# A change to a kernel

A Trainium2 kernel in raw Bass. Each change is traced through the code before it is run; then its result is given, and at the end why.

## The inputs

From the reference program:

~~~python
kernel_name = 'mk_recurrent_d2_jaxref_r8_dc5f8d'
~~~

The reference program's inputs, by name, type and shape:

~~~text
L0_attn_x: float32 [2, 1024, 128]
L0_attn_WQ: float32 [128, 128]
L0_attn_WK: float32 [128, 128]
L0_attn_WV: float32 [128, 128]
L0_attn_WO: float32 [128, 128]
L0_ffn_gate: float32 [128, 8]
L0_ffn_experts_w1: float32 [8, 128, 512]
L0_ffn_experts_w2: float32 [8, 512, 128]
L0_ffn_experts_w3: float32 [8, 128, 512]
L1_attn_W_omega: float32 [128, 128]
L1_attn_b_omega: float32 [128]
L1_attn_log_scale: float32 [128]
L1_attn_ln_gamma: float32 [512]
L1_attn_ln_beta: float32 [512]
L1_attn_W1: float32 [256, 512]
L1_attn_b1: float32 [256]
L1_attn_W2: float32 [128, 256]
L1_attn_b2: float32 [128]
L1_ffn_router_w: float32 [128, 8]
L1_ffn_w0_kernel: float32 [8, 128, 688]
L1_ffn_w1_kernel: float32 [8, 128, 688]
L1_ffn_wo_kernel: float32 [8, 688, 128]
~~~

## The kernel

This version passes the check below. Parts that the changes do not touch are left out, as marked.

~~~python
from contextlib import ExitStack
import numpy as np
import concourse.bass as bass
from concourse import mybir
ALU = mybir.AluOpType
ACT = mybir.ActivationFunctionType
F32 = mybir.dt.float32
BF16 = mybir.dt.bfloat16
I32 = mybir.dt.int32
I16 = mybir.dt.int16
AX_X = mybir.AxisListType.X
P = 128
B, S, D = 2, 1024, 128
T = B * S
NT = T // P
H, DK = 16, 8
HG = 4
NG = B * (H // HG)
QT = S // P
E = 8
# ... lines 21 to 24 left out
KR = 9 * DK
# ... lines 26 to 31 left out
BIG = 3.0e38
EPS = 1e-5
W_META, ID_META = D, D + 1
SCALE = float(DK) ** -0.5
C_ID, C_UP, C_LT, C_SEL, C_K128, C_BLK, C_SLOT, C_DUMP = 0, 128, 256, 384, 392, 408, 448, 576
C_GRP = 608
C_W = 624
TWO_PI = 2.0 * float(np.pi)
CW1 = 6.28125
CW2 = float(np.float32(TWO_PI - CW1))
CW3 = float(np.float32(TWO_PI - CW1 - CW2))
ROUND = 12582912.0
PI_DOWN = 3.1415925
HALF_PI = float(np.float32(np.pi / 2))
def heads_of(j, n):
    if n > 256:
        return (j,)
# ... lines 49 to 115 stand in the diff
    out_t = out.rearrange("b (n p) d -> p (b n) d", p=P)
    qscr = nc.dram_tensor("q_parts", (P, 3, T), BF16, kind="Internal").ap()
    kscr = nc.dram_tensor("k_parts", (P, 3, 3, T), BF16, kind="Internal").ap()
    xs0 = nc.dram_tensor("slots0", (NB0 * P, ROW), F32, kind="Internal").ap()
    dest1 = nc.dram_tensor("dest1", (SLOTS1 + 2 * T, 1), I32, kind="Internal").ap()
    ys = [nc.dram_tensor("results0", (2 * T + NB0 * P, D), F32, kind="Internal").ap(),
          nc.dram_tensor("results1", (2 * T + SLOTS1, D), F32, kind="Internal").ap()]
    with ExitStack() as ctx:
        def sb(name, shape, dt=F32):
            return ctx.enter_context(nc.sbuf_tensor(name, shape, dt))
        def sem(name):
            return ctx.enter_context(nc.semaphore(name))
# ... lines 128 to 142 left out
        rt = sb("rt", [P, 11, NT, E])
        rs = sb("rs", [P, 8, NT])
        sel_b = sb("sel_b", [P, 2, NT, E], BF16)
        cmp = sb("cmp", [P, NB0 * E])
        posn = sb("posn", [P, 2, NT], I32)
        blk_f = sb("blk_f", [P, 4, NB0])
        blk_e = sb("blk_e", [P, NB0], I32)
        gate_sb = sb("gate_sb", [P, 2, 32])
        AW, MW = 101 * 256, 66 * 256
        arena = sb("arena", [P, AW + MW])
        def region(at, words, dt=F32):
# ... lines 154 to 160 stand in the diff
        stacked = region(22784, 1024, BF16).rearrange("p (w t) -> p w t", w=2)
        spread_w = region(23808, HG * KR, BF16).rearrange("p (w j r) -> p w j r", w=2, j=HG)
        V = region(20480, NT * H * 9).rearrange("p (n h d) -> p n h d", n=NT, h=H)
        OT = region(22784, 1024)
        mrow = region(23808, 1024, BF16).rearrange("p (s t) -> p s t", s=2)
# ... lines 166 to 177 stand in the diff
        w2_sb = region(A2 + 8192, 4096)
        o = A2 + 12288
        xb0 = region(o, XB0 * ROW).rearrange("p (s c) -> p s c", s=XB0); o += XB0 * ROW
        yb0 = region(o, YB0 * ROW).rearrange("p (s c) -> p s c", s=YB0); o += YB0 * ROW
        xT0 = region(o, 256).rearrange("p (s c) -> p s c", s=2); o += 256
        sg0 = region(o, 1024).rearrange("p (s c) -> p s c", s=2); o += 1024
        hid0 = region(20480, 1024).rearrange("p (s c) -> p s c", s=2)
        hT0 = region(o, 1024).rearrange("p (s c) -> p s c", s=2)
        assert o + 1024 <= AW + MW
        attnT = region(0, 2048)
        s_sb = region(2048, 2048).rearrange("p (n d) -> p n d", d=D)
# ... lines 189 to 201 left out
        assert 24256 + 1024 <= AW
# ... lines 203 to 206 left out
        dest = region(25792, E * 4, I32)
        sums = shared[:, 0:1024].rearrange("p (a t) -> p a t", a=2)
        vecs = sb("vecs", [P, 16])
        ctxT = region(A2, 8192).rearrange("p (c t) -> p c t", c=4)
        tmpA = region(A2 + 8192, 2048)
        tmpB = region(A2 + 10240, 2048)
        cosT = region(A2 + 12288, 2048)
        sinT = region(A2 + 14336, 2048)
        h1g = region(A2 + 8192, 4096).rearrange("p (o t) -> p o t", o=2)
        banks = ctx.enter_context(nc.psum_tensor("banks", [P, 8, 512], F32))
        psE = banks[:, 0:4, :].rearrange("p (s a) c -> p s (a c)", s=2)
# ... lines 218 to 224 stand in the diff
            aT_ps aT_sb s_ps s_done rows_ready scattered blkpos_ready a_ps a_sb g_ps u_ps
            sg_done hid_done ht_ps ht_done y_ps y_done f_done gated ew_free om_ps om_done
            phi_ready abs_ready trig_done ctx_ready sq_done st_ps wprep cb_ps rb_diag rb_ps
            rb_sb h1_ps h1_pre h1_act h2_ps s1_done out_done dve_chain route_op gates_exp gates_d v_ones
            r_done p2_done mem_set zero_o x2_done wg_ps wg_done el_done sqrt_in sqrt_out
            y1_done disp_ps disp_sb oh_ready dest_in sin_done u1_ps g1_ps hid1_done act1_done gate_zero lt_ps lt_sb"""
        Z = {n: sem(n) for n in names.split()}
        ld_x = [sem(f"ld_x{i}") for i in range(2)]
        qk_store = [sem(f"qk_store{i}") for i in range(B)]
        slot_in = [sem(f"slot_in{i}") for i in range(3)]
        xb_in = [sem(f"xb_in{i}") for i in range(XB0)]
# ... lines 236 to 254 left out
        def _(sp):
            for b in range(B):
                sp.dma_start(x_in[:, QT * b:QT * b + QT, :], x_t[:, QT * b:QT * b + QT, :]).then_inc(ld_x[b], 16)
# ... lines 258 to 262 left out
            sp.dma_start(wo_sb, WO).then_inc(Z["ld_proj"], 16)
            sp.dma_start(region(23808, HG * KR, I16)[0:3 * HG * DK, :], spread_rows[0:3 * HG * DK, :]).then_inc(Z["ld_spread"], 16)
# ... lines 265 to 267 left out
            def store_parts(b):
                cols = slice(b * S, (b + 1) * S)
# ... lines 270 to 273 left out
            def load_group(g):
                b, hq = divmod(g, H // HG)
                slot = g % 3
                if g < 3 or g == H // HG:
                    sp.wait_ge(qk_store[b], 64)
                if g >= 3:
                    sp.wait_ge(Z["e_ready"], EXP_UNITS * (g - 2))
                sp.dma_start(QK[0:KR, slot, :, 1, :],
                             bass.AP(kscr.tensor, HG * hq * KR * T + b * S,
                                     [[T, KR], [KR * T, HG], [1, S]])).then_inc(slot_in[slot], 16)
                for j in range(HG):
                    sp.dma_start(QK[0:KR, slot, j, 0, :],
                                 bass.AP(qscr.tensor, (HG * hq + j) * DK * 3 * T + b * S,
                                         [[T, 3 * DK], [0, 3], [1, S]])).then_inc(slot_in[slot], 16)
# ... lines 288 to 292 left out
            zero_rows = region(0, 12288, I16).rearrange("p (s m t) -> p s m t", s=3, t=S)
            for s in range(3):
                sp.dma_start(zero_rows[KR:TALL, s, :, :],
                             bass.AP(spread_rows.tensor, 3 * HG * DK * 2 * HG * KR, [[0, TALL - KR], [0, 2 * HG], [1, S]])).then_inc(Z["zeros_in"], 16)
            for g in range(NG):
# ... lines 298 to 300 left out
                for j in range(HG):
                    sp.dma_start(QK[TALL:TALL + 3, g % 3, j, 0, :], mrow[32 * j:32 * j + 3, g % 2, :]).then_inc(Z["mrow_in"], 16)
                if 2 <= g + 2 < NG:
# ... lines 304 to 308 left out
                elif g == 2:
                    sp.dma_start(w3_sb.rearrange("p (e i) -> p e i", e=E), w3.rearrange("e h i -> h e i")).then_inc(Z["ld_moe0"], 16)
                elif g == 3:
                    sp.dma_start(w2_sb.rearrange("p (e k h) -> p e k h", e=E, k=4),
                                 w2.rearrange("e (k p) h -> p e k h", p=P)).then_inc(Z["ld_moe0"], 16)
                elif g == 4:
                    sp.dma_start(dest1[0:SLOTS1, :].rearrange("(p j) o -> p (j o)", p=P), ids[:, 2 * NT:4 * NT]).then_inc(Z["pads1_in"], 16)
                elif g == 5:
                    sp.dma_start(ys[1][0:2 * T, :], pad_rows[0:2 * T, 0:D]).then_inc(Z["pads1_in"], 16)
                elif g == 7:
# ... lines 319 to 325 stand in the diff
            sp.dma_start(iota, bass.AP(pos_rows.tensor, 2 * S, [[0, P], [1, 512]])).then_inc(Z["ld_L1"], 16)
            sp.dma_start(WomT_sb, WomT).then_inc(Z["ld_L1"], 16)
            sp.dma_start(W1g, W1T.rearrange("(c p) o -> p c o", p=P)).then_inc(Z["ld_L1"], 16)
            sp.dma_start(W2T_sb, W2T.rearrange("(c p) o -> p c o", p=P)).then_inc(Z["ld_L1"], 16)
            sp.dma_start(b2_sb, bass.AP(b2.tensor, 0, [[0, P], [1, D]])).then_inc(Z["ld_L1"], 16)
            sp.dma_start(vecs[:, 0:1], b_om.rearrange("(p o) -> p o", o=1)).then_inc(Z["ld_L1"], 16)
            sp.dma_start(vecs[:, 1:2], log_scale.rearrange("(p o) -> p o", o=1)).then_inc(Z["ld_L1"], 16)
            sp.dma_start(vecs[:, 2:6], gamma.rearrange("(c p) -> p c", p=P), allow_slow_non_contiguous=True).then_inc(Z["ld_L1"], 16)
            sp.dma_start(vecs[:, 6:10], beta.rearrange("(c p) -> p c", p=P), allow_slow_non_contiguous=True).then_inc(Z["ld_L1"], 16)
            sp.dma_start(vecs[:, 10:12], b1.rearrange("(c p) -> p c", p=P), allow_slow_non_contiguous=True).then_inc(Z["ld_L1"], 16)
# ... lines 336 to 341 left out
            for c in range(2):
                tiles = slice(8 * c, 8 * c + 8)
                sp.dma_start(ya[:, tiles, :], ys[0][c * S:(c + 1) * S, :].rearrange("(n p) d -> p n d", p=P)).then_inc(ld_y[c], 16)
                sp.dma_start(yb[:, tiles, :], ys[0][T + c * S:T + (c + 1) * S, :].rearrange("(n p) d -> p n d", p=P)).then_inc(ld_y[c], 16)
            def load_expert(e):
# ... lines 347 to 349 left out
                for w, k in enumerate((w0k, w1k)):
# ... lines 351 to 364 left out
            for c in range(2):
                tiles = slice(8 * c, 8 * c + 8)
                sp.dma_start(ya[:, tiles, :], ys[1][c * S:(c + 1) * S, :].rearrange("(n p) d -> p n d", p=P)).then_inc(ld_y1[c], 16)
                sp.dma_start(yb[:, tiles, :], ys[1][T + c * S:T + (c + 1) * S, :].rearrange("(n p) d -> p n d", p=P)).then_inc(ld_y1[c], 16)
# ... lines 369 to 373 left out
        def _(pool):
            pool.memset(V, 1.0).then_inc(Z["v_ones"], 1)
            pool.memset(mpart[:, :, :], -BIG).then_inc(Z["mem_set"], 1)
            pool.memset(MP, 0.0).then_inc(Z["mem_set"], 1)
            def scatter_rows():
                for a in range(2):
                    for n in range(NT):
                        pool.wait_ge(Z["e_ready"], SCATTER_AT + 4 * (NT * a + n))
# ... lines 382 to 392 left out
            pool.wait_ge(Z["sel_ps"], 4 * HG)
            for s in range(3):
                if s:
                    pool.wait_ge(Z["tall_set"], 2 * s)
                pool.memset(QK[TALL:P, s, :, 1, :], 1.0).then_inc(Z["tall_set"], 1)
                pool.wait_ge(Z["tall_set"], 2 * s + 1)
                pool.memset(QK[TALL:P, s, :, 0, :], 0.0).then_inc(Z["tall_set"], 1)
# ... lines 400 to 421 left out
        def _(act):
# ... lines 423 to 425 left out
            for b in range(B):
                act.wait_ge(Z["sqrt0_in"], b + 1)
                act.activation(rstd[:, 1, QT * b:QT * b + QT], rstd[:, 0, QT * b:QT * b + QT], ACT.Sqrt).then_inc(Z["sqrt0_out"], 1)
            act.wait_ge(Z["v_ones"], 1)
            def spread_out(copy, u):
                w, half, j = u // 2 % 2, u % 2, u // 4
                act.wait_ge(Z["sel_ps"], u + 1)
                return copy(QK[0:KR, 0, j, w, 512 * half:512 * half + 512], banks[0:KR, SPREAD_BANK[u % 4], :])
            def across_copy(c):
                act.wait_ge(Z["xT_ps"], c + 1)
                act.copy(xnT[:, 512 * c:512 * c + 512], psM[:, 0, :]).then_inc(Z["xT_sb"], 1)
            across_copy(0)
            for c in range(4):
                cols = slice(512 * c, 512 * c + 512)
                for v in (2 * c, 2 * c + 1):
                    part = (parts_q, parts_k)[v % 2]
                    act.wait_ge(Z["proj_ps"], v + 1)
                    act.copy(part[:, 0, cols], psE[:, v % 2, 0:512]).then_inc(Z["p1_done"], 1)
                if c < 3:
                    across_copy(c + 1)
                for v in (2 * c, 2 * c + 1):
                    part = (parts_q, parts_k)[v % 2]
                    act.wait_ge(Z["r_done"], v + 1)
                    act.copy(part[:, 1, cols], rem[:, v % 2, :]).then_inc(Z["p2_done"], 1)
                act.wait_ge(Z["v_ps"], c + 1)
                act.copy(V[:, 4 * c:4 * c + 4, :, 0:DK],
                         psM[:, 1, :].rearrange("p (n h d) -> p n h d", n=4, h=H)).then_inc(Z["v_sb"], 1)
            for u in range(0, 4 * HG, 2):
                spread_out(act.copy, u).then_inc(Z["sel_a"], 1)
            act.wait_ge(Z["xn_ready"], 1)
            act.copy(rows[1][:, :, 0:D], xn).then_inc(Z["rows_ready"], 1)
            act.wait_ge(qk_store[0], 64)
            act.wait_ge(qk_store[1], 64)
            e = 0
# ... lines 460 to 471 stand in the diff
                    elif step[0] == "counts":
# ... lines 473 to 483 stand in the diff
                    act.wait_ge(Z["u_ps"], j - 1)
                act.copy(xT0[:, c % 2, :], psO[:, 0:P]).then_inc(Z["a_sb"], 1)
            def silu(c, j):
                act.wait_ge(Z["g_ps"], j + 1)
                if not isinstance(j, int) or j >= 2:
                    act.wait_ge(Z["hid_done"], j - 1)
                act.activation(sg0[:, c % 2, :], psE[:, c % 2, 0:512], ACT.Silu).then_inc(Z["sg_done"], 1)
            def h_copy(c, j):
                act.wait_ge(Z["ht_ps"], j + 1)
                if not isinstance(j, int) or j >= 2:
                    act.wait_ge(Z["y_ps"], j - 1)
                act.copy(hT0[:, c % 2, :], psM[:, c % 2, :]).then_inc(Z["ht_done"], 1)
# ... lines 496 to 509 left out
            for c in range(4):
                act.wait_ge(Z["aT_ps"], c + 1)
                act.copy(attnT[:, 512 * c:512 * c + 512], psM[:, c % 2, :]).then_inc(Z["aT_sb"], 1)
            for c in range(4):
                act.wait_ge(Z["s_ps"], c + 1)
                act.copy(s_sb[:, 4 * c:4 * c + 4, :], psM[:, c % 2, :].rearrange("p (n d) -> p n d", d=D)).then_inc(Z["s_done"], 1)
# ... lines 516 to 523 left out
            for c in range(4):
                act.wait_ge(Z["xT_ps"], 5 + c)
                act.copy(xnT[:, 512 * c:512 * c + 512], psM[:, c % 2, :]).then_inc(Z["xT_sb"], 1)
            act.wait_ge(Z["lt_ps"], 1)
            act.copy(act1[:, 0, :], psE[:, 0, 0:512]).then_inc(Z["lt_sb"], 1)
            act.wait_ge(Z["gates_d"], 2)
            act.activation(rt[:, 1, :, :], rt[:, 1, :, :], ACT.Exp).then_inc(Z["gates_exp"], 1)
            for g in range(G1):
                act.wait_ge(Z["disp_ps"], g + 1)
                act.copy(XT1[:, :, g, :], psM[:, g % 2, :].rearrange("p (e c) -> p e c", e=E)).then_inc(Z["disp_sb"], 1)
# ... lines 534 to 539 left out
            for e in range(E):
                for k in range(HT):
# ... lines 542 to 557 left out
                    elif (e, k) == (7, 1):
                        act.wait_ge(Z["sum_ps"], 1)
                        act.copy(sums[:, 0, :], psO[:, 0:512]).then_inc(Z["sum_sb"], 1)
            act.wait_ge(Z["sum_ps"], 2)
            act.copy(sums[:, 1, :], psO[:, 512:1024]).then_inc(Z["sum_sb"], 1)
            sqrt_of(2)
            for c in range(4):
                act.wait_ge(Z["rb_ps"], c + 1)
                act.copy(cosT[:, 512 * c:512 * c + 512], psO[:, 512 * (c % 2):512 * (c % 2) + 512]).then_inc(Z["rb_sb"], 1)
# ... lines 567 to 575 left out
        def _(dve):
# ... lines 577 to 593 left out
            def refine(tiles):
                var, sq, inv, t = (rstd[:, i, tiles] for i in range(4))
# ... lines 596 to 609 left out
            R = [rt[:, i, :, :] for i in range(11)]
# ... lines 611 to 615 left out
            def moments(b):
                tiles = slice(QT * b, QT * b + QT)
                dve.wait_ge(ld_x[b], 16)
                for n in range(QT * b, QT * b + QT):
                    ins = dve.bn_stats(stat[:, n, :], x_in[:, n, :])
                link(ins)
                for n in range(QT * b, QT * b + QT):
                    ins = dve.bn_aggr(mv[:, n, :], stat[:, n, :])
                link(ins)
                dve.tensor_scalar(rstd[:, 0, tiles], mv[:, tiles, 1], EPS, None, ALU.add).then_inc(Z["sqrt0_in"], 1)
            def normalised(b):
                tiles = slice(QT * b, QT * b + QT)
                dve.wait_ge(Z["sqrt0_out"], b + 1)
                refine(tiles)
                for n in range(QT * b, QT * b + QT):
# ... lines 631 to 640 left out
            dve.memset(tail_mask[:, 0:512 - P], 0.0)
            dve.tensor_copy(tail_mask[:, 512 - P:512], C[:, C_UP:C_UP + P])
# ... lines 643 to 645 left out
            for c in range(4):
# ... lines 647 to 661 left out
                if c == 1:
                    dve.wait_ge(Z["rem_done"], 4)
                    for w, part in enumerate((parts_q, parts_k)):
                        for a in range(3):
                            ins = dve.tensor_copy(stacked[32 * a:32 * a + 32, w, :], part[0:32, a, 0:S])
                    ins.then_inc(Z["stacked_done"], 1)
            for u in range(1, 4 * HG, 2):
                w, half, j = u // 2 % 2, u % 2, u // 4
                dve.wait_ge(Z["sel_ps"], u + 1)
                dve.tensor_copy(QK[0:KR, 0, j, w, 512 * half:512 * half + 512], banks[0:KR, SPREAD_BANK[u % 4], :]).then_inc(Z["sel_d"], 1)
# ... lines 672 to 693 left out
            def choice0():
                yield from first_max_steps(R[0], r_[0], R[2], R[4], r_[4])
                yield begin(dve.scalar_tensor_tensor(R[1], R[2], -BIG, R[0], ALU.mult, ALU.add))
# ... lines 697 to 737 left out
                dve.tensor_copy(posn[:, 0, :], r_[6])
                yield dve.tensor_copy(posn[:, 1, :], r_[7]).then_inc(Z["routed"], 1)
                c40 = cmp[:, :].rearrange("p (j e) -> p j e", e=E)
                yield begin(dve.tensor_tensor(c40, C[:, C_BLK:C_BLK + NB0].unsqueeze(2).to_broadcast([P, NB0, E]),
                                              blk_f[:, 1, 0:E].unsqueeze(1).to_broadcast([P, NB0, E]), ALU.is_ge))
                after()
                yield begin(dve.tensor_reduce(blk_f[:, 3, :], c40, AX_X, ALU.add))
                after()
                yield dve.tensor_scalar(blk_e[:, :], blk_f[:, 3, :], float(E - 1), None, ALU.min).then_inc(Z["blkpos_ready"], 1)
            choice, positions = choice0(), positions0()
            unit = 0
# ... lines 749 to 755 stand in the diff
                        _, g, heads, i, half = step
                        n = min(512, (i + 1) * P - 512 * half)
                        ps = unit_ready()
                        part = mpart[:, :, :].rearrange("p (j i) h -> p j i h", j=HG)[:, heads[0]:heads[-1] + 1, i, half]
# ... lines 760 to 766 stand in the diff
                        ins.then_inc(Z["m_free"], 1)
# ... lines 768 to 776 stand in the diff
                        next(positions)
                    elif step[0] == "counts":
                        ps = unit_ready()
                        dve.tensor_copy(R[5], ps[:, 0:128].rearrange("p (n e) -> p n e", e=E))
                        dve.tensor_copy(R[6], ps[:, 256:384].rearrange("p (n e) -> p n e", e=E)).then_inc(Z["pre_sb"], 1)
                        dve.wait_ge(Z["pre_sb"], 1)
                        dve.sem_inc(Z["m_free"], 1)
                        unit += 1
                    elif step[0] == "negmax":
                        g = step[1]
                        mp = MP[:, g % 2, :, :]
                        dve.wait_ge(Z["m_free"], unit)
# ... lines 789 to 793 left out
                    elif step[0] == "maxrow":
                        _, g, half = step
                        ps = unit_ready()
                        if g >= 2:
                            dve.wait_ge(Z["mrow_in"], 64 * (g - 1))
                        dve.tensor_copy(mrow[:, g % 2, 512 * half:512 * half + 512], ps).then_inc(Z["mrow_ready"], 1)
                        dve.wait_ge(Z["mrow_ready"], 2 * g + half + 1)
                        dve.sem_inc(Z["m_free"], 1)
                        unit += 1
                    elif step[0] == "turn":
                        _, g, half = step
                        b, hq = divmod(g, H // HG)
                        ps = unit_ready().rearrange("p (n j c) -> p n j c", n=4, j=HG)
                        dve.wait_ge(Z["m_free"], unit)
                        link(dve.reciprocal(rc[:, :, :], ps[:, :, :, DK]))
                        n0 = QT * b + 4 * half
                        dve.tensor_tensor(attn[:, n0:n0 + 4, 32 * hq:32 * hq + 32].rearrange("p n (j d) -> p n j d", j=HG),
                                          ps[:, :, :, 0:DK], rc[:, :, :].unsqueeze(3).to_broadcast([P, 4, HG, DK]),
                                          ALU.mult).then_inc(Z["m_free"], 1)
                        unit += 1
            assert next(choice, None) is None and next(positions, None) is None
# ... lines 815 to 821 left out
            def result(c, j, uses):
# ... lines 823 to 826 left out
                dve.tensor_scalar(yb[:, 0:D], psO[:, 512:512 + D], xb[:, W_META:ID_META], None, ALU.mult)
# ... lines 828 to 841 left out
            def combine(sem_, value, c):
                tiles = slice(8 * c, 8 * c + 8)
                dve.wait_ge(sem_, value)
                dve.tensor_tensor(ya[:, tiles, :], ya[:, tiles, :], yb[:, tiles, :], ALU.add).then_inc(Z["f_done"], 1)
            def finish(layer, c):
                tiles = slice(4 * c, 4 * c + 4)
                dve.wait_ge(Z["gated"], 2 * layer + c // 2 + 1)
                link(dve.tensor_tensor(ya[:, tiles, :], ya[:, tiles, :], s_sb[:, tiles, :], ALU.mult))
                return dve.tensor_tensor(x1[:, tiles, :], x1[:, tiles, :], ya[:, tiles, :], ALU.add)
# ... lines 851 to 863 left out
            link(dve.tensor_tensor(vecs[:, 14:16], psO[:, 0:2], vecs[:, 10:12], ALU.add))
# ... lines 865 to 868 left out
            dve.tensor_copy(R[0].rearrange("p (c n) e -> p c n e", c=4),
                            psM[:, 0, :].rearrange("p (n c r) -> p c n r", n=4, c=4)[:, :, :, 0:E]).then_inc(Z["lg_sb"], 1)
            dve.wait_ge(Z["lg_sb"], 2)
# ... lines 872 to 891 left out
            def pair(a):
                return a.rearrange("p (g i) e -> p g i e", i=2)
            for a in range(2):
                link(dve.tensor_tensor(pair(pre[a])[:, :, 1, :], pair(pre[a])[:, :, 1, :], pair(tot[a])[:, :, 0, :], ALU.add))
            link(dve.tensor_tensor(pair(R[9])[:, :, 0, :], pair(tot[0])[:, :, 0, :], pair(tot[0])[:, :, 1, :], ALU.add))
            link(dve.tensor_scalar(pair(R[9])[:, :, 0, :], pair(R[9])[:, :, 0, :], float(C1), None, ALU.min))
            slots = C[:, C_SLOT:C_SLOT + NT * E].rearrange("p (n e) -> p n e", e=E)
            for a in range(2):
                if a == 1:
                    for i in range(2):
                        link(dve.tensor_tensor(pair(pre[1])[:, :, i, :], pair(pre[1])[:, :, i, :], pair(R[9])[:, :, 0, :], ALU.add))
# ... lines 903 to 930 left out
            def summed_half(c, t, b):
                cols = slice(S * b, S * b + S)
                link(dve.tensor_tensor_scan(t[:, cols], ones_f[:, 0:1].to_broadcast([P, S]), ctxT[:, c, cols], 0.0, ALU.mult, ALU.add))
            def averaged(t):
                tv = t.rearrange("p (b t) -> p b t", b=B)
                link(dve.tensor_tensor(tv, tv, rpos.unsqueeze(1).to_broadcast([P, B, S]), ALU.mult))
            def phase_half(b):
                cols = slice(S * b, S * b + S)
                dve.wait_ge(Z["om_done"], 4)
                link(dve.tensor_tensor_scan(tmpB[:, cols], ones_f[:, 0:1].to_broadcast([P, S]), tmpA[:, cols], 0.0, ALU.mult, ALU.add))
            def phase_less(w):
                link(dve.scalar_tensor_tensor(tmpB, tmpA, -w, tmpB, ALU.mult, ALU.add))
            def first_layer_centred():
                dve.wait_ge(Z["wg_ps"], 1)
                for c in range(4):
                    ins = dve.tensor_tensor(W1g[:, c, :], W1g[:, c, :], psO[:, 512:768], ALU.subtract)
# ... lines 947 to 993 left out
            def context_norm():
                dve.wait_ge(Z["st_ps"], 1)
                for a in range(2):
                    ins = dve.tensor_copy(r_[a].rearrange("p (c n) -> p c n", c=4),
                                          psO[:, 512 * a:512 * a + 512].rearrange("p (n c r) -> p c n r", n=4, c=4)[:, :, :, 0])
# ... lines 999 to 1031 left out
            def attended(c):
                dve.wait_ge(Z["h2_ps"], c + 1)
                tiles = slice(4 * c, 4 * c + 4)
                dve.tensor_tensor(s_sb[:, tiles, :], psM[:, c % 2, :].rearrange("p (n d) -> p n d", d=D),
                                  s_sb[:, tiles, :], ALU.add).then_inc(Z["s1_done"], 1)
                dve.wait_ge(Z["s1_done"], c + 1)
            def weighted(c):
                tiles = slice(8 * c, 8 * c + 8)
                dve.wait_ge(ld_y1[c], 32)
                for a, y in enumerate((ya, yb)):
                    ins = dve.tensor_tensor(y[:, tiles, :], y[:, tiles, :],
                                            rows[a][:, tiles, W_META:ID_META].to_broadcast([P, 8, D]), ALU.mult)
# ... lines 1044 to 1058 left out
        def _(pe):
# ... lines 1060 to 1086 left out
            def logits(ps):
                for n in range(NT):
                    ins = pe.matmul(ps[:, E * n:E * n + E], xnT[:, P * n:P * n + P], gate_sb[:, 0, 0:E], start=True, stop=True)
                ins.then_inc(Z["lg_ps"], 1)
            def counts(l, n, ps):
                pe.wait_ge(Z["selb_ready"], l + 1)
                chosen = sel_b[:, 0:n // 128, :, :].rearrange("p a n e -> p (a n e)")
                pe.matmul(ps[:, 0:n], before_b, chosen, start=True, stop=True)
                pe.matmul(ps[:, 256:256 + n], ones_b, chosen, start=True, stop=True).then_inc(Z["pre_ps"], 1)
            pe.wait_ge(Z["ld_spread"], 16)
            pe.wait_ge(Z["stacked_done"], 1)
            for u in range(4 * HG):
# ... lines 1099 to 1102 left out
                    pe.wait_ge(Z["sel_d" if u % 2 else "sel_a"], u // 2 - 1)
                pe.matmul(banks[0:KR, SPREAD_BANK[u % 4], :], spread_w[0:3 * HG * DK, w, j, :],
                          stacked[0:3 * HG * DK, w, 512 * half:512 * half + 512], start=True, stop=True).then_inc(Z["sel_ps"], 1)
            pe.wait_ge(Z["v_sb"], 4)
            pe.wait_ge(Z["rem_done"], 8)
            pe.wait_ge(Z["bc_done"], 1)
            pe.wait_ge(Z["mem_set"], 2)
            pe.wait_ge(Z["sel_a"], 2 * HG)
            pe.wait_ge(Z["sel_d"], 2 * HG)
            unit = 0
# ... lines 1113 to 1121 stand in the diff
                    pe.wait_ge(Z["zeros_in"], 48)
                    pe.wait_ge(Z["tall_set"], 6)
                if 0 <= k < NG:
# ... lines 1125 to 1139 stand in the diff
                    elif step[0] == "p1":
                        _, g, heads, i, half = step
                        slot = g % 3
                        if g > loaded:
                            if g > 0:
                                pe.wait_ge(slot_in[slot], 16 * (HG + 1) * (g // 3 + (slot > 0)))
                            loaded = g
                        n = min(512, (i + 1) * P - 512 * half)
                        ps = unit_free()
                        for at, j in enumerate(heads):
                            ins = pe.matmul(ps[:, at * n:at * n + n], QK[0:rows_p1, slot, j, 0, P * i:P * i + P],
                                            QK[0:rows_p1, slot, j, 1, 512 * half:512 * half + n], start=True, stop=len(heads) == 1)
                            if len(heads) > 1:
                                ins = pe.matmul(ps[:, at * n + n - P:at * n + n], ident_b, upper_b, start=False, stop=True)
                        ins.then_inc(Z["m_ready"], 1)
# ... lines 1155 to 1161 stand in the diff
                        pe.wait_ge(Z["pre_ps"], 1)
                        pe.sem_inc(Z["m_ready"], 1)
                        unit += 1
                    elif step[0] == "maxrow":
                        _, g, half = step
                        pe.wait_ge(Z["mp_ready"], g + 1)
                        ps = unit_free()
                        for i in range(4):
                            for j in range(HG):
                                ins = pe.matmul(ps[32 * j:32 * j + 32, P * i:P * i + P],
                                                MP[:, g % 2, j * QT + 4 * half + i, :], ident_b, start=True, stop=True)
# ... lines 1173 to 1196 stand in the diff
                            ins = pe.transpose(ps[:, P * n:P * n + P], OT[:, q:q + P], ident)
                        ins.then_inc(Z["turned"], 1)
                        pe.wait_ge(Z["turned"], 2 * g + half + 1)
                        pe.sem_inc(Z["m_ready"], 1)
                        unit += 1
            pe.wait_ge(Z["m_free"], unit)
            def turn_in(c, j, uses):
                pe.wait_ge(xb_in[c % XB0], 16 * uses)
                if not isinstance(j, int) or j >= 1:
                    pe.wait_ge(Z["a_sb"], j)
                pe.transpose(psO[:, 0:P], xb0[:, c % XB0, 0:D], ident).then_inc(Z["a_ps"], 1)
# ... lines 1208 to 1228 left out
            def down(c, j):
# ... lines 1230 to 1233 left out
                for k in range(4):
                    ins = pe.matmul(psO[:, 512:512 + D], hT0[:, c % 2, P * k:P * k + P],
# ... lines 1236 to 1270 left out
            for c in range(4):
# ... lines 1272 to 1274 left out
                for n in range(4):
                    q = P * (4 * c + n)
                    ins = pe.matmul(psM[:, c % 2, P * n:P * n + P], attnT[:, q:q + P], wo_sb, start=True, stop=True)
# ... lines 1278 to 1280 left out
            for o in range(2):
                for c in range(4):
                    ins = pe.matmul(psO[:, o:o + 1], W1g[:, c, P * o:P * o + P], vecs[:, 6 + c:7 + c], start=(c == 0), stop=(c == 3))
# ... lines 1284 to 1301 left out
            counts(1, 256, psM[:, 1, :])
# ... lines 1303 to 1307 left out
            for c in range(4):
                ins = pe.matmul(psO[:, 512:768], ones_d[:, :], W1g[:, c, :], start=(c == 0), stop=(c == 3))
# ... lines 1310 to 1342 left out
            def moments(a, src):
                pe.wait_ge(*((Z["ctx_ready"], 2) if a == 0 else (Z["sq_done"], 4)))
                for f in range(4):
                    for c in range(4):
                        ins = pe.matmul(psO[32 * c:32 * c + 32, 512 * a:512 * a + 512], ones_d[:, 0:32], src[f][:, 512 * c:512 * c + 512],
# ... lines 1348 to 1359 left out
            for a in range(2):
                pe.wait_ge(Z["sum_sb"], a + 1)
                for n in range(4):
                    ins = pe.transpose(psO[:, 512 * a + P * n:512 * a + P * n + P], sums[:, a, P * n:P * n + P], ident)
            ins.then_inc(Z["st_ps"], 1)
            def spread_scales():
                pe.wait_ge(Z["rb_diag"], 1)
                for c in range(4):
                    if c >= 2:
                        pe.wait_ge(Z["rb_sb"], c - 1)
                    pe.matmul(psO[:, 512 * (c % 2):512 * (c % 2) + 512], ones_f[:, :], sinT[:, 512 * c:512 * c + 512],
# ... lines 1371 to 1402 left out
def shape_constants():
# ... lines 1404 to 1407 left out
    c[:, C_UP:C_UP + P] = np.where(p[None, :] > p[:, None], -BIG, 0.0)
# ... lines 1409 to 1412 left out
    slot = np.arange(E)[None, :] * C1 + 1 + 0 * n[:, None]
    c[:, C_SLOT:C_SLOT + NT * E] = slot.reshape(-1)[None, :]
# ... lines 1415 to 1418 left out
    t = np.arange(1, S + 1, dtype=np.float64)
# ... lines 1420 to 1422 left out
    spread = np.zeros((3, HG, DK, 2, HG, DK, 3, 3), np.int16)
    for j in range(HG):
        for d in range(DK):
# ... lines 1426 to 1428 left out
    spread = np.concatenate([spread.reshape(3 * HG * DK, 2 * HG * KR), np.zeros((2, 2 * HG * KR), np.int16)])
# ... lines 1430 to 1432 left out
def kernel(**inputs):
# ... lines 1434 to 1448 left out
    out = nc.dram_tensor("out_0_dram", (B, S, D), _mybir.dt.float32, kind="ExternalOutput").ap()
# ... lines 1450 to 1454 left out
~~~

## The check

Each version is built for the chip and then run in the instruction-level simulator with its race detector on. The run must end, and the outputs must be finite and agree with the reference within bounds. A version can fail by a data race, a semaphore race, a deadlock, NaN or inf, wrong values, a read of memory that it has not written, or a refusal by the build. The simulator fills memory that was never written with NaN and refuses most reads of bytes that still belong to an earlier tile.

## Change 1, to the kernel above

~~~diff
--- before.py
+++ after.py
@@ -49,67 +49,83 @@
     if n > 128:
         return (j, j + 1) if j % 2 == 0 else ()
     return tuple(range(HG)) if j == 0 else ()
-def exp_steps(kt, j):
+STAGES = [(half, kt) for half in range(2) for kt in range(QT // 2 * half + QT // 2)]
+NS = len(STAGES)
+def exp_steps(stage):
+    half, kt = STAGES[stage]
+    heads = [heads_of(j, 512 - max(0, P * kt - 512 * half)) for j in range(HG)]
+    return [("exp", stage, h) for h in heads if h]
+def max_steps(g, i):
     steps = []
-    for half in range(2 if kt < QT // 2 else 1):
-        heads = heads_of(j, min(512, S - P * kt - 512 * half))
-        if heads:
-            steps.append(("exp", kt, heads, half))
-    return steps
-def max_steps(g, j, tiles):
-    steps = []
-    for i in tiles:
+    for j in range(HG):
         for half in range(2 if i >= QT // 2 else 1):
             heads = heads_of(j, min(512, (i + 1) * P - 512 * half))
             if heads:
                 steps.append(("p1", g, heads, i, half))
     return steps
-def exp_units(kt):
-    return sum(len(exp_steps(k, j)) for k in range(kt) for j in range(HG))
-EXP_UNITS = exp_units(QT)
+def exp_units(stages):
+    return sum(len(exp_steps(r)) for r in range(stages))
+EXP_UNITS = exp_units(NS)
 TALL = 96
 CHOICE_STEPS = 13
 POSITION_STEPS = 22
 SPREAD_BANK = (1, 3, 0, 2)
-SCATTER_AT = 3 * EXP_UNITS + 40
-def max_tiles(k, kt):
-    if kt < QT // 2:
-        return k + 1, ([[7, 0], [6, 1], [5, 2], [4, 3]] if k < 1 else [[7], [4], [5], [2]])[kt]
-    return k + 2, ([] if k < 0 else [[0], [6], [3], [1]][kt - QT // 2])
+SCATTER_AT = 4 * EXP_UNITS + 4
+FIRST_TILES, LATER_TILES = (7, 4, 5, 2), (0, 6, 3, 1)
+FIRST_PAIRS = 23
+def opening_plan():
+    plan = []
+    for i in (7, 0, 6, 1, 5, 2, 4, 3):
+        plan += max_steps(0, i)
+        if i == 1:
+            plan.append(("logits",))
+    return plan + [("negmax", 0), ("maxrow", 0, 0), ("maxrow", 0, 1)]
+def routing_step(k, pair):
+    turn = 12 * (k - 1) + pair // 3
+    if k < 1 or pair % 3 != 1 or pair // 3 >= 12:
+        return []
+    if turn < CHOICE_STEPS:
+        return [("choice",)]
+    if turn == CHOICE_STEPS + 1:
+        return [("counts",)]
+    return [("position",)] if CHOICE_STEPS + 2 <= turn < CHOICE_STEPS + 2 + POSITION_STEPS else []
 def step_plan(k):
+    if k < 0:
+        return opening_plan()
+    tiles = FIRST_TILES if k else FIRST_TILES + LATER_TILES
+    first = [s for i in tiles for s in max_steps(k + 1, i)] if k + 1 < NG else []
+    later = [s for i in LATER_TILES for s in max_steps(k + 2, i)] if k + 2 < NG else []
     plan = []
-    for kt in range(QT):
-        for j in range(HG):
-            exps = exp_steps(kt, j) if 0 <= k < NG else []
-            g, tiles = max_tiles(k, kt)
-            p1 = max_steps(g, j, tiles) if g < NG else []
-            for n in range(max(len(exps), len(p1))):
-                plan += exps[n:n + 1] + p1[n:n + 1]
-            turn = 16 * (k - 1) + 2 * kt + j // 2
-            if 1 <= k < NG and j % 2 == 1:
-                if turn < CHOICE_STEPS:
-                    plan.append(("choice",))
-                elif turn == CHOICE_STEPS + 1:
-                    plan.append(("counts",))
-                elif CHOICE_STEPS + 2 <= turn < CHOICE_STEPS + 2 + POSITION_STEPS:
-                    plan.append(("position",))
-            if (k, kt, j) == (-1, 1, 3):
-                plan.append(("logits",))
-            if j == 1 and k >= 0:
-                if kt > 0:
-                    if k < NG:
-                        plan.append(("pv", k, kt - 1))
-                elif k > 0:
-                    plan.append(("pv", k - 1, QT - 1))
-            if (kt, j) == (0, 3) and k > 0:
-                plan.append(("evac", k - 1))
-            if (kt, j) == (1, 3) and k > 0:
-                plan += [("turn", k - 1, 0), ("turn", k - 1, 1)]
-            if (kt, j) == (3, 3) and k + 1 < NG:
+    pair = 0
+    for r in range(NS):
+        exps = exp_steps(r) if k < NG else []
+        for n, step in enumerate(exps):
+            plan.append(step)
+            if pair < FIRST_PAIRS:
+                plan += first[len(first) * pair // FIRST_PAIRS:len(first) * (pair + 1) // FIRST_PAIRS]
+            else:
+                plan += later[pair - FIRST_PAIRS:pair - FIRST_PAIRS + 1]
+            plan += routing_step(k, pair)
+            pair += 1
+            if k + 1 < NG and pair == FIRST_PAIRS:
                 plan.append(("negmax", k + 1))
-            if (kt, j) == (4, 3) and k + 1 < NG:
+            if k + 1 < NG and pair == FIRST_PAIRS + 1:
                 plan += [("maxrow", k + 1, 0), ("maxrow", k + 1, 1)]
+            if n == (len(exps) - 1) // 2:
+                plan += value_steps(k, r)
+        if not exps:
+            plan += value_steps(k, r)
+        if r == 2 and k > 0:
+            plan.append(("turn", k - 1, 1))
+        if r == 6 and k < NG:
+            plan.append(("turn", k, 0))
     return plan
+def value_steps(k, r):
+    if r < 2:
+        return [("pv", k - 1, NS - 2 + r)] + ([("evac", k - 1, 1)] if r == 1 else []) if k > 0 else []
+    if k == NG:
+        return []
+    return [("pv", k, r - 2)] + ([("evac", k, 0)] if r - 2 == QT // 2 - 1 else [])
 def build(nc, x, WQ, WK, WV, WO, gate, w1, w2, w3, WomT, b_om, log_scale, gamma, beta, W1T, b1, W2T, b2,
           router, w0k, w1k, wok, consts, pos_rows, ids, pad_rows, spread_rows, out):
     x_t = x.rearrange("b (n p) d -> p (b n) d", p=P)
@@ -154,7 +170,7 @@
             a = arena[:, at:at + words]
             return a if dt is F32 else a.bitcast(dt)
         QK = region(0, 12288, BF16).rearrange("p (s j o t) -> p s j o t", s=3, j=HG, o=2)
-        Pr = region(12288, 8192).rearrange("p (s j t) -> p s j t", s=2, j=HG)
+        Pr = region(12288, 8192).rearrange("p (s j t) -> p s j t", s=4, j=HG)
         parts_q = region(12288, 3072, BF16).rearrange("p (g t) -> p g t", g=3)
         parts_k = region(12288 + 3072, 3072, BF16).rearrange("p (g t) -> p g t", g=3)
         rem = region(12288 + 6144, 1024).rearrange("p (s t) -> p s t", s=2)
@@ -166,12 +182,12 @@
         MP = region(24832, 1024, BF16).rearrange("p (s m c) -> p s m c", s=2, m=32)
         x_in = region(AW + 12288, 2048).rearrange("p (n d) -> p n d", d=D)
         wqkv = region(AW + 14336, 512).rearrange("p (w d) -> p w d", w=4)
-        masked = region(AW + 14848, 768, BF16).rearrange("p (s c) -> p s c", s=3)
-        tail_mask = region(AW + 15616, 512)
+        masked = region(AW + 14848, 1024, BF16).rearrange("p (s c) -> p s c", s=4)
+        tail_mask = region(AW + 15872, 512)
         mpart = sb("mpart", [P, 32, 2])
         msm = sb("msm", [P, 4, 32])
         rc = sb("rc", [P, 4, HG])
-        wo_sb = region(AW + 16160, P)
+        wo_sb = region(AW + 16384, P)
         A2 = AW
         w1_sb = region(A2, 4096)
         w3_sb = region(A2 + 4096, 4096)
@@ -218,7 +234,8 @@
         psM = banks[:, 4:6, :]
         psO = banks[:, 6:8, :].rearrange("p a c -> p (a c)")
         ring_e = [banks[:, i, :] for i in range(3)]
-        ring_m = [banks[:, 3 + i, :] for i in range(3)]
+        ring_m = [banks[:, 3 + i, :] for i in range(4)]
+        O = banks[:, 7, :]
         names = """sum_ps sum_sb ld_const bc_done zeros_in tall_set half_ready sqrt0_in sqrt0_out ld_spread stacked_done sel_ps sel_a sel_d ld_proj ld_moe0 ld_posr ld_L1 pads_in pads1_in xn_ready xT_ps xT_sb proj_ps
             p1_done rem_done v_ps v_sb ld_gate lg_ps lg_sb selb_ready pre_ps pre_sb routed
             m_ready m_free e_ready e_free pv_done o_evac turned mp_ready mrow_ready mrow_in
@@ -319,7 +336,7 @@
                     sp.wait_ge(Z["scattered"], 16 * 2 * NT)
                     for c in range(XB0):
                         load_block(c, c)
-            sp.wait_ge(Z["pv_done"], NG * QT)
+            sp.wait_ge(Z["pv_done"], NG * NS)
             sp.dma_start(x1, x_t).then_inc(Z["ld_posr"], 16)
             sp.dma_start(pscale, bass.AP(pos_rows.tensor, 0, [[0, P], [1, S]])).then_inc(Z["ld_L1"], 16)
             sp.dma_start(rpos, bass.AP(pos_rows.tensor, S, [[0, P], [1, S]])).then_inc(Z["ld_L1"], 16)
@@ -460,12 +477,13 @@
             for k in range(NG + 1):
                 for step in step_plan(k):
                     if step[0] == "exp":
-                        _, kt, heads, half = step
-                        r, n = QT * k + kt, min(512, S - P * kt - 512 * half)
+                        _, stage, heads = step
+                        half, kt = STAGES[stage]
+                        r, n = NS * k + stage, 512 - max(0, P * kt - 512 * half)
                         act.wait_ge(Z["e_ready"], e + 1)
-                        if r >= 2:
-                            act.wait_ge(Z["pv_done"], r - 1)
-                        act.activation(Pr[:, r % 2, heads[0]:heads[-1] + 1, 512 * half:512 * half + n],
+                        if r >= 4:
+                            act.wait_ge(Z["pv_done"], r - 3)
+                        act.activation(Pr[:, r % 4, heads[0]:heads[-1] + 1, 0:n],
                                        ring_e[e % 3][:, 0:len(heads) * n].rearrange("p (j c) -> p j c", j=len(heads)), ACT.Exp,
                                        scale=SCALE).then_inc(Z["e_free"], 1)
                         e += 1
@@ -473,11 +491,11 @@
                         act.wait_ge(Z["gates_d"], 1)
                         act.activation(rs[:, 3, :], rs[:, 2, :], ACT.Exp).then_inc(Z["gates_exp"], 1)
                     elif step[0] == "evac":
-                        g = step[1]
-                        act.wait_ge(Z["pv_done"], QT * (g + 1))
+                        _, g, half = step
+                        act.wait_ge(Z["pv_done"], NS * g + (NS if half else QT // 2))
                         if g >= 1:
-                            act.wait_ge(Z["turned"], 2 * g)
-                        act.copy(OT, psO[:, :]).then_inc(Z["o_evac"], 1)
+                            act.wait_ge(Z["turned"], 2 * (g - 1) + half + 1)
+                        act.copy(OT[:, 512 * half:512 * half + 512], O).then_inc(Z["o_evac"], 1)
             def x_copy(c, j):
                 act.wait_ge(Z["a_ps"], j + 1)
                 if not isinstance(j, int) or j >= 2:
@@ -749,7 +767,7 @@
             dve.wait_ge(Z["mem_set"], 2)
             def unit_ready():
                 dve.wait_ge(Z["m_ready"], unit + 1)
-                return ring_m[unit % 3]
+                return ring_m[unit % 4]
             for k in range(-1, NG + 1):
                 for step in step_plan(k):
                     if step[0] == "p1":
@@ -760,7 +778,7 @@
                         if len(heads) > 1:
                             ins = dve.tensor_reduce(part, ps[:, 0:len(heads) * n].rearrange("p (j c) -> p j c", j=len(heads)), AX_X, ALU.max)
                         elif i // 4 == half:
-                            ins = dve.tensor_tensor_reduce(masked[:, unit % 3, 0:n], ps[:, 0:n], tail_mask[:, 512 - n:512], 1.0, -BIG,
+                            ins = dve.tensor_tensor_reduce(masked[:, unit % 4, 0:n], ps[:, 0:n], tail_mask[:, 512 - n:512], 1.0, -BIG,
                                                            ALU.add, ALU.max, part)
                         else:
                             ins = dve.tensor_reduce(part, ps[:, 0:n], AX_X, ALU.max)
@@ -768,9 +786,9 @@
                         unit += 1
                     elif step[0] == "logits":
                         dve.wait_ge(Z["lg_ps"], 1)
-                        dve.tensor_copy(rt[:, 0, :, :], psO[:, 0:NT * E].rearrange("p (n e) -> p n e", e=E)).then_inc(Z["lg_sb"], 1)
+                        dve.tensor_copy(rt[:, 0, :, :], O[:, 0:NT * E].rearrange("p (n e) -> p n e", e=E)).then_inc(Z["lg_sb"], 1)
                         dve.wait_ge(Z["lg_sb"], 1)
-                        dve.memset(psO[:, :], 0.0).then_inc(Z["zero_o"], 1)
+                        dve.memset(O, 0.0).then_inc(Z["zero_o"], 1)
                     elif step[0] == "choice":
                         next(choice)
                     elif step[0] == "position":
@@ -1113,9 +1131,9 @@
             e = 0
             loaded = -1
             def unit_free():
-                if unit >= 3:
-                    pe.wait_ge(Z["m_free"], unit - 2)
-                return ring_m[unit % 3]
+                if unit >= 4:
+                    pe.wait_ge(Z["m_free"], unit - 3)
+                return ring_m[unit % 4]
             for k in range(-1, NG + 1):
                 rows_p1 = KR if k < 0 else TALL
                 if k == 0:
@@ -1125,15 +1143,16 @@
                     pe.wait_ge(Z["mrow_in"], 64 * (k + 1))
                 for step in step_plan(k):
                     if step[0] == "exp":
-                        _, kt, heads, half = step
-                        q, slot = P * kt + 512 * half, k % 3
-                        n = min(512, S - q)
+                        _, stage, heads = step
+                        half, kt = STAGES[stage]
+                        q, slot = max(P * kt, 512 * half), k % 3
+                        n = 512 * half + 512 - q
                         if e >= 3:
                             pe.wait_ge(Z["e_free"], e - 2)
                         for at, j in enumerate(heads):
                             ins = pe.matmul(ring_e[e % 3][:, at * n:at * n + n], QK[:, slot, j, 1, P * kt:P * kt + P],
-                                            QK[:, slot, j, 0, q:q + n], start=True, stop=half > 0)
-                            if half == 0:
+                                            QK[:, slot, j, 0, q:q + n], start=True, stop=kt // 4 != half)
+                            if kt // 4 == half:
                                 ins = pe.matmul(ring_e[e % 3][:, at * n:at * n + P], upper_b, ident_b, start=False, stop=True)
                         ins.then_inc(Z["e_ready"], 1)
                         e += 1
@@ -1155,7 +1174,7 @@
                         unit += 1
                     elif step[0] == "logits":
                         pe.wait_ge(Z["ld_gate"], 32)
-                        logits(psO[:, 0:512])
+                        logits(O)
                     elif step[0] == "counts":
                         ps = unit_free()
                         counts(0, 128, ps)
@@ -1173,24 +1192,22 @@
                         ins.then_inc(Z["m_ready"], 1)
                         unit += 1
                     elif step[0] == "pv":
-                        _, g, kt = step
+                        _, g, stage = step
+                        half, kt = STAGES[stage]
                         b, hq = divmod(g, H // HG)
-                        r = QT * g + kt
-                        pe.wait_ge(Z["e_free"], EXP_UNITS * g + exp_units(kt + 1))
-                        if kt == 0 and g > 0:
-                            pe.wait_ge(Z["o_evac"], g)
+                        q, r = max(P * kt - 512 * half, 0), NS * g + stage
+                        pe.wait_ge(Z["e_free"], EXP_UNITS * g + exp_units(stage + 1))
+                        if kt == 0 and r > 0:
+                            pe.wait_ge(Z["o_evac"], 2 * g + half)
                         elif kt == 0:
                             pe.wait_ge(Z["zero_o"], 1)
-                        for half in range(kt // 4, 2):
-                            q0, q1 = max(P * kt, 512 * half), 512 * half + 512
-                            for j in range(HG):
-                                ins = pe.matmul(psO[32 * j:32 * j + DK + 1, q0:q1], V[:, QT * b + kt, HG * hq + j, :],
-                                                Pr[:, r % 2, j, q0 - P * kt:q1 - P * kt], start=(kt == 0),
-                                                stop=(kt == 4 * half + 3))
+                        for j in range(HG):
+                            ins = pe.matmul(O[32 * j:32 * j + DK + 1, q:512], V[:, QT * b + kt, HG * hq + j, :],
+                                            Pr[:, r % 4, j, 0:512 - q], start=(kt == 0), stop=(kt == 4 * half + 3))
                         ins.then_inc(Z["pv_done"], 1)
                     elif step[0] == "turn":
                         _, g, half = step
-                        pe.wait_ge(Z["o_evac"], g + 1)
+                        pe.wait_ge(Z["o_evac"], 2 * g + half + 1)
                         ps = unit_free()
                         for n in range(4):
                             q = P * (4 * half + n)
~~~

### Trace

1. Hunks in order.
 - Plan functions: `STAGES`, `NS`, `exp_steps(stage)`, `max_steps(g, i)`, `SCATTER_AT`, `opening_plan`, `routing_step`, `step_plan` and `value_steps` reorder all steps.
 - `Pr`: 2 slots of 1024 columns become 4 of 512.
 - `masked` grows to 4 slots; `tail_mask` and `wo_sb` move.
 - PSUM: `ring_m` becomes banks 3-6 and `O` becomes bank 7.
 - SP waits `pv_done` on `NG * NS`.
 - ACT: exp indices and waits change; evac is done per half.
 - DVE: rings go modulo 4; logits and memset use `O`.
 - PE: `unit_free`, exp, logits, pv and turn waits change.

2. Stage counts. `range(QT // 2 * half + QT // 2)` gives 4 stages for half 0 and 8 for half 1, so NS = 12. Exp widths in half 0 are 512, 384, 256, 128, giving 4+4+2+1 = 11 units. Half 1 has 16 units for kt 0-3, then 11, so 27. EXP_UNITS = 38, equal to the old 8+8+6+5+4+4+2+1.

3. Do all max steps get emitted? FIRST_TILES (7, 4, 5, 2) give 8+5+6+4 = 23 steps over 23 pairs. LATER_TILES (0, 6, 3, 1) give 1+8+4+2 = 15, and pairs 23 to 37 are 15 places. For k = 0, 38 steps spread over 23 pairs by the integer quotient, ending at 38. Nothing is dropped.

4. Is `mpart` overwritten before negmax reads it? `negmax k+1` is appended when pair reaches 23, at the end of stage 6; `later[0]` (group k+2) follows in stage 7 on the same DVE queue. Group 2's late tiles land in k = 0 and its first tiles in k = 1 before negmax 2. Group 1 is complete within k = 0. The reads inside negmax sit partly in left-out, unaltered lines.

5. Routing. Pairs 1, 4, ..., 34 give 12 turns per k. Choices are turns 0-12, counts turn 14, positions 15-36; turn 36 is k = 4, pair 1. Both generators are exhausted for the assert. Counts at turn 14 come after the choices on every engine, so ACT's `gates_d` wait has its producer behind it. `SCATTER_AT` = 156, and the last Pool wait is 156+124 = 280, below 304. Scatter's other waits are left out. SP waits for `scattered` at g = 7, after the group 7 mrow DMAs, so PE can still reach 280 in step 7.

6. Score arithmetic. For half 1, kt = 2: q = 512, n = 512, no mask, stop True. For half 1, kt = 5: q = 640, n = 384, mask on columns 0-127. For half 0, kt = 3: q = 384, n = 128, all four heads in one bank. A later head's start clears the bank's bits only after the earlier head's mask matmul was issued, and the Trainium skill's PSUM page says PE writes land in issue order. So each head's two-part sum is closed by then.

7. Does pv read what exp wrote? Exp writes `Pr[:, r % 4, ..., 0:n]`; pv reads `0:512 - q` with q = max(P·kt − 512·half, 0), the same n. The output is `O[..., q:512]`. At kt = 0, q is 0, so start covers the whole bank in each quadrant; later stages accumulate. Stops fall at kt 3 and 7. Values agree.

8. `Pr` reuse. Exp r waits `pv_done` ≥ r−3, which is pv r−4 done, the last user of slot r % 4. Pv r−2 sits in the middle of stage r, so pv r−4 was issued two stages earlier. Pv waits `e_free` through stage+1: for r = 0 that is 4, and for the last stage 38·8 = 304. No cycle appears.

9. `O` reuse over one bank. evac(k,0) stands at r = 5 after pv stage 3 and waits 12g+4. Stage 4 (half 1, kt 0) waits `o_evac` ≥ 2g+1. evac(k,1) stands in the next k at r = 1 after pv stage 11 and waits 12g+12; stage 0 of the next group waits 2(g+1). For g = 0 the first wait is `zero_o`. PE thus never writes bank 7 during an ACT read, which the PSUM page's collision warning requires.

10. `OT` reuse. turn(g,0) is at r = 6 of k = g, and turn(g,1) at r = 2 of g+1, so `turned` counts 2g+1, 2g+2. evac(g,half) waits 2(g−1)+half+1, exactly the previous turn of that half. Turn waits `o_evac` 2g+half+1. At k = 8, stages 10 and 11, evac(7,1) and turn(7,1) are emitted. The halves are disjoint columns.

11. Are the unused partitions of `O` defined? pv writes 9 rows per quadrant while evac reads 128 partitions. `dve.memset(O, 0.0)` covers bank 7 after logits, and pv 0 waits for it. Bank 6 no longer needs zeros: `ring_m` units write what they read.

12. Ring of four. `unit_free` waits `m_free` ≥ unit−3, so unit−4 is finished. `masked[:, unit % 4]` follows the same period: at unit 4, `m_ready` 5 implies unit 0 was freed. Keeping modulo 3 would have left a rewrite unordered; it was changed. Units are consumed by DVE in plan order on both sides. Bank 6's first use is unit 3, after `bc_done`, `v_sb` and `sel_*` waits.

13. QK slots. p1 for k+2 after pair 23 waits `slot_in`; SP's load in iteration k waits `e_ready` ≥ 38k, already reached. The mrow DMA for k+1 touches partitions 96-98, while p1 reads rows 0-95. No conflict.

14. Space. `masked` is AW+14848 to 15872, `tail_mask` to 16384, `wo_sb` to 16512, under 16896. `wo_sb` loads early and is read after layer 0's expert blocks, so `hT0` must stay below it. XB0, YB0 and ROW are left out, but the tiles are contiguous up to `hT0`'s end and the old `wo_sb` survived at 16160, so that end is at most 16160.

15. Moved writes. turn(0,0) now writes `attn` inside k = 0, earlier than before; the address of `attn` is in left-out lines, so an alias cannot be excluded or shown. SP's tail wait is raised to 96, the full count of pv steps; OT was also still in use after that point before.

16. Weighing. No count, slot, bank or wait disagrees in the printed lines. The riskiest new access is half 1's start in bank 7 over half 0's results, closed by `pe.wait_ge(Z["o_evac"], 2 * g + half)`. What remains is hidden: the place of `attn`, and any unprinted wait on `pv_done` or `o_evac`. The forecast is a pass.

Verdict before the run: it passes the check (chance of passing: 82 in 100).

### Result

The version passed the check. It also gave the right result on a Trainium2 chip.

## Why change 1 passed

A near version failed with a data race:

~~~text
RaceCondition: Single-core race (core 0)
WRITE(arena) without proper synchronization with prior op WRITE(arena) which is DVE instruction #110, but this WRITE is only synchronized with DVE instructions through #109.
[cut]
~~~

From that version to this one:

~~~diff
--- before.py
+++ after.py
@@ -183,10 +183,10 @@
         x_in = region(AW + 12288, 2048).rearrange("p (n d) -> p n d", d=D)
         wqkv = region(AW + 14336, 512).rearrange("p (w d) -> p w d", w=4)
-        masked = region(AW + 14848, 768, BF16).rearrange("p (s c) -> p s c", s=3)
-        tail_mask = region(AW + 15616, 512)
+        masked = region(AW + 14848, 1024, BF16).rearrange("p (s c) -> p s c", s=4)
+        tail_mask = region(AW + 15872, 512)
         mpart = sb("mpart", [P, 32, 2])
         msm = sb("msm", [P, 4, 32])
         rc = sb("rc", [P, 4, HG])
-        wo_sb = region(AW + 16160, P)
+        wo_sb = region(AW + 16384, P)
         A2 = AW
         w1_sb = region(A2, 4096)
@@ -779,5 +779,5 @@
                             ins = dve.tensor_reduce(part, ps[:, 0:len(heads) * n].rearrange("p (j c) -> p j c", j=len(heads)), AX_X, ALU.max)
                         elif i // 4 == half:
-                            ins = dve.tensor_tensor_reduce(masked[:, unit % 3, 0:n], ps[:, 0:n], tail_mask[:, 512 - n:512], 1.0, -BIG,
+                            ins = dve.tensor_tensor_reduce(masked[:, unit % 4, 0:n], ps[:, 0:n], tail_mask[:, 512 - n:512], 1.0, -BIG,
                                                            ALU.add, ALU.max, part)
                         else:
@@ -1175,5 +1175,5 @@
                     elif step[0] == "logits":
                         pe.wait_ge(Z["ld_gate"], 32)
-                        logits(psO[:, 0:512])
+                        logits(O)
                     elif step[0] == "counts":
                         ps = unit_free()
~~~

It could most easily have broken at the `masked` scratch, whose period must match the deeper unit ring. `unit_free` now waits `pe.wait_ge(Z["m_free"], unit - 3)`, so `m_ready` for unit u proves to the DVE only that units through u−4 are finished. The passing version writes `masked[:, unit % 4, 0:n]`, whose previous writer is at the latest u−4.

The near version kept three slots and `unit % 3`, so a slot could last have been written by u−3, one unit beyond what is proven. In the opening plan, tile 7 takes units 0-7 with masked writes at 1, 3, 5, 7; tile 0 takes unit 8; tile 6 starts at 9 and writes masked at 10. Units 7 and 10 both use slot 1, and unit 10 is ordered only through unit 6. That matches a write needing DVE #110 but ordered only "through #109"; this pair is likely, as the message does not name it.

The rule comes from code and message: this checker wants a DVE write over an earlier DVE write ordered by a semaphore wait or an explicit drain. The fourth slot also forced `tail_mask` and `wo_sb` to move.

The near version's `logits(psO[:, 0:512])` wrote bank 6 while the DVE copies from `O`, bank 7. The part of the message shown does not speak of it.

The trace in hindsight. The forecast was right. Step 12 decided it: "Keeping modulo 3 would have left a rewrite unordered" is the near version's fault.



Recounted and sound: 11 + 27 = 38 exp units, 23 + 15 max steps, `SCATTER_AT` 156 with last wait 280, 96 pv steps, `wo_sb` ending at 16512 below 16896.

Step 16 ranked the bank 7 reuse as riskiest, while the failure shown lay in step 12's scratch.

Steps 4, 5, 12, 13, 14 and 15 leaned partly on left-out lines; step 14's bound of 16160 for `hT0` is an inference from the old kernel. The pass settles the hidden `attn` doubt and the moved `wo_sb` for this check, and the chip gave the right result.

To carry over. When a change deepens a ring of units and loosens its wait from u−3 to u−4, check that every scratch buffer indexed by the same unit number has at least the new depth, and that its growth has moved its neighbours.
